# A change to a kernel

A Trainium2 kernel in raw Bass. Each change is traced through the code before it is run; then its result is given, and at the end why.

## The inputs

From the reference program:

~~~python
kernel_name = 'mk_conv_preact_d2_conv_nchw1024_r2_dc38d5'
_drawn_inputs = setup_inputs
def setup_inputs(seed: int=0):
    np.random.seed(seed)
    _w = jnp.asarray
    def _rec_inputs():
        import jax
        import jax.numpy as jnp
        _gk = jax.random.key(seed)
        x = -0.000125 + 0.9999 * jax.random.normal(jax.random.fold_in(_gk, 1), (8, 512, 32, 32), jnp.float32)
        return x
    x = _rec_inputs()
    def _L0_conv_setup():
        import jax, jax.numpy as jnp
        import numpy as np
        CS = 5
        PAD = CS // 2
        EPS = 1e-12
        key = jax.random.key(seed)
        k1, k2, k3 = jax.random.split(key, 3)
        B, C, H, W = (8, 512, 32, 32)
        OC, INC = (512, C + CS * CS)
        feature = jax.random.normal(k1, (B, C, H, W), dtype=jnp.float32)
        conv_w = jax.random.normal(k2, (OC, INC), dtype=jnp.float32) * 0.02
        conv_b = jax.random.normal(k3, (OC,), dtype=jnp.float32) * 0.02
        return {'feature': feature, 'conv_w': conv_w, 'conv_b': conv_b}
    _L0_conv_all = _L0_conv_setup()
    _L0_conv_in = {k: v for k, v in _L0_conv_all.items() if k in ('conv_w', 'conv_b')}
    del _L0_conv_all
    def _L1_conv_setup():
        import jax, jax.numpy as jnp
        import numpy as np
        K = 5
        PAD = K // 2
        EPS = 1e-12
        key = jax.random.key(seed)
        k1, k2, k3 = jax.random.split(key, 3)
        b, c, h, w = (8, 512, 32, 32)
        out_ch = 512
        feature = jax.random.normal(k1, (b, c, h, w), dtype=jnp.float32)
        conv_w = jax.random.normal(k2, (out_ch, c + K * K), dtype=jnp.float32) * 0.02
        conv_b = jax.random.normal(k3, (out_ch,), dtype=jnp.float32) * 0.02
        return {'feature': feature, 'conv_w': conv_w, 'conv_b': conv_b}
    _L1_conv_all = _L1_conv_setup()
    _L1_conv_in = {k: v for k, v in _L1_conv_all.items() if k in ('conv_w', 'conv_b')}
    del _L1_conv_all
    return {'x': x, 'L0_conv_conv_w': _L0_conv_in['conv_w'], 'L0_conv_conv_b': _L0_conv_in['conv_b'], 'L1_conv_conv_w': _L1_conv_in['conv_w'], 'L1_conv_conv_b': _L1_conv_in['conv_b']}
def setup_inputs(seed=0):
    import zlib
    import numpy as np
    out = dict(_drawn_inputs(seed))
    spreads = {}
    factors = {'L0_conv_conv_b': 4.569, 'L1_conv_conv_b': 4.788}
    for name, (base, spread) in spreads.items():
        noise = np.random.default_rng([zlib.crc32(name.encode()), seed]).standard_normal(out[name].shape)
        drawn = base * np.exp(spread * noise) if base else spread * noise
        out[name] = jnp.asarray(drawn.astype(out[name].dtype))
    for name, factor in factors.items():
        out[name] = (out[name] * factor).astype(out[name].dtype)
    return out
~~~

## The kernel

This version passes the check below.

~~~python
from contextlib import ExitStack
import concourse.bass as bass
from concourse import mybir
ALU = mybir.AluOpType
ACT = mybir.ActivationFunctionType
AX = mybir.AxisListType
F32 = mybir.dt.float32
F16 = mybir.dt.float16
I32 = mybir.dt.int32
P = 128
HALF = 512
BATCHES, LAYERS = 8, 2
UNITS = BATCHES * LAYERS
TEAM = 4
LAG = 2
RING = 4
XRING = 5
V_SCALE = 256.0
W_SCALE = 1024.0
def unit_layer(u):
    return u // TEAM % LAYERS
def unit_batch(u):
    return u // (LAYERS * TEAM) * TEAM + u % TEAM
ORDER = [(unit_layer(u), unit_batch(u)) for u in range(UNITS)]
assert sorted(ORDER) == [(l, b) for l in range(LAYERS) for b in range(BATCHES)]
def build(nc, x, w0, b0, w1, b1, out):
    B, C, HI, WI = x.shape
    PIX = HI * WI
    KT = C // P
    CI = w0.shape[1]
    S = 5
    R = S // 2
    NS = S * S
    GROUP = C // 32
    ROWS = P // WI
    BLOCKS = PIX // P
    BAND = (ROWS + 2 * R) * WI
    PAIRS = BLOCKS // 2
    REACH = 2 * R * WI + S
    CENTRE = R * WI + R
    SPAN = HALF // WI
    PW = WI + 2 * R
    PSZ = PW * (HI + 2 * R)
    BACK = 32
    NROWS = BACK + NS + 1
    MIR = (HI - 1) * PW + WI
    GPAD = 64
    GSZ = GPAD + BLOCKS * P * BAND + GPAD
    GROUPS = 2 * KT
    BN = 6
    assert (B, UNITS) == (BATCHES, B * LAYERS) and BAND * 2 == HALF
    weights = (w0, w1)
    biases = (b0, b1)
    x_v = x.rearrange("b (t p) h w -> b p t (h w)", p=P)
    out_v = out.rearrange("b (t p) h w -> b p t (h w)", p=P)
    ctx = ExitStack()
    with ctx:
        def sb(name, shape, dt):
            return ctx.enter_context(nc.sbuf_tensor(name, shape, dt))
        def ps(name, shape, dt):
            return ctx.enter_context(nc.psum_tensor(name, shape, dt))
        def sem(name):
            return ctx.enter_context(nc.semaphore(name))
        band_dram = nc.dram_tensor("band_dram", (2, GSZ), F32)
        rows_dram = nc.dram_tensor("rows_dram", (2, (NS + 1) * PSZ), F32)
        xs = sb("xs", [P, XRING, KT, PIX], F32)
        opnd = sb("opnd", [P, RING, 2, KT, PIX], F16)
        wh = sb("wh", [P, LAYERS, KT, C], F16)
        whh = sb("whh", [P, LAYERS, KT, C], F16)
        wl = sb("wl", [P, LAYERS, KT, C], F16)
        wvol = sb("wvol", [P, LAYERS, C], F16)
        vol = sb("vol", [P, 2, PIX], F16)
        v2 = sb("v2", [P, 2, PIX], F32)
        band = sb("band", [P, PAIRS, HALF], F32)
        skew = sb("skew", [P, BLOCKS, REACH], F32)
        nbr = sb("nbr", [P, BLOCKS, NROWS], F32)
        rows = sb("rows", [NROWS, PSZ], F32)
        mirror = sb("mirror", [NS, HI * PW], F32)
        rn_far = sb("rn_far", [NS, HI * PW], F32)
        rn_own = sb("rn_own", [NS, HI * PW], F32)
        act_out = sb("act_out", [P, 2, HALF], F32)
        ident = sb("ident", [P, P], F32)
        avg = sb("avg", [P, P], F32)
        stats = sb("stats", [P, KT, 2, BN], F32)
        mv = sb("mv", [P, KT, 2], F32)
        gmv = sb("gmv", [P, KT, 2], F32)
        gvar = sb("gvar", [P, KT], F32)
        gstd = sb("gstd", [P, KT], F32)
        grs = sb("grs", [P, KT], F32)
        gtmp = sb("gtmp", [P, KT], F32)
        affine = sb("affine", [P, 2, 2, KT], F32)
        nsq = sb("nsq", [P, BLOCKS], F32)
        nrm = sb("nrm", [P, BLOCKS], F32)
        rn0 = sb("rn0", [P, BLOCKS], F32)
        rtmp = sb("rtmp", [P, BLOCKS], F32)
        rn = sb("rn", [P, BLOCKS], F32)
        carrier = sb("carrier", [P, 16], F32)
        wmax = sb("wmax", [P, LAYERS, KT], F32)
        wup = sb("wup", [P, LAYERS, KT], F32)
        wdown = sb("wdown", [P, LAYERS, KT], F32)
        bias = sb("bias", [P, LAYERS, KT], F32)
        w_raw = [a[:, 0:KT * CI].rearrange("p (t n) -> p t n", t=KT) for a in (
            opnd[:, RING - 1, :, :, :].rearrange("p a t n -> p (a t n)").bitcast(F32),
            xs[:, XRING - 1, :, :].rearrange("p t n -> p (t n)"))]
        conv_ps = ps("conv_ps", [P, 4, HALF], F32)
        gram_ps = ps("gram_ps", [P, 2, HALF], F32)
        turn_ps = ps("turn_ps", [P, 2, HALF], F32)
        const_step = sem("const_step")
        pads_out = sem("pads_out")
        w_in = [sem(f"w_in{l}") for l in range(LAYERS)]
        x_in = [[sem(f"x_in{q}_{t}") for t in range(KT)] for q in range(XRING)]
        x_out = [sem(f"x_out{t}") for t in range(KT)]
        w_step = sem("w_step")
        w_scaled = sem("w_scaled")
        w_turned = sem("w_turned")
        w_high = sem("w_high")
        w_half = sem("w_half")
        w_low = sem("w_low")
        bn_step = sem("bn_step")
        group_avg = sem("group_avg")
        gn_step = sem("gn_step")
        gn_root = sem("gn_root")
        high = sem("high")
        twice = sem("twice")
        low = sem("low")
        gram = sem("gram")
        band_sb = sem("band_sb")
        band_out = sem("band_out")
        skew_in = sem("skew_in")
        rn_step = sem("rn_step")
        rn_root = sem("rn_root")
        turned = sem("turned")
        rows_v = sem("rows_v")
        rows_a = sem("rows_a")
        rows_out = sem("rows_out")
        mirror_in = sem("mirror_in")
        corr_step = sem("corr_step")
        vol_high = sem("vol_high")
        vol_low = sem("vol_low")
        conv = sem("conv")
        relu = sem("relu")
        x_sum = sem("x_sum")
        CONSTS = 11
        BN_STEPS = KT + KT + 2
        GN_STEPS = 11
        RN_STEPS = 8
        CORR_STEPS = 3
        W_STEPS = 5
        W_HIGHS = KT + 2
        W_LOWS = KT + 1
        def wait(eng, s, value):
            if not isinstance(value, int) or value > 0:
                eng.wait_ge(s, value)
        def ring_slot(b):
            return b % XRING
        def slots(eng, step):
            for k in range(-1, UNITS + LAG):
                step(k, k, 0)
        def valid(u):
            return 0 <= u < UNITS
        def corr():
            return rn_far[:, :].rearrange("s (h w) -> s h w", w=PW)[:, :, 0:WI]
        def image(a):
            return a.rearrange("p (h w) -> p h w", w=WI)
        def w_turned_at(l, n):
            return conv_ps[:, n, :] if l == 0 and n < KT else gram_ps[:, n % 2, :]
        FIRST_AT = lambda k0: 0 if k0 == 1 else 2
        V2_ON_POOL = (0, 1, 2, 3)
        AFFINE_AT = lambda k0: 0 if k0 > 1 else FIRST_AT(k0)
        NORM_AT = lambda k0: {0: 4, 1: 1}.get(k0, 2)
        TURN_LATE = (1, 2)
        VOL_AT = lambda k0: {1: 4, 2: 6, 3: 6}.get(k0, 1)
        def turned_in(k0, g):
            if k0 - 1 in TURN_LATE and g == 0:
                return k0 - 1
            return k0 if valid(k0) and k0 not in TURN_LATE and g == 5 else None
        W_AT = 3
        W1_SLOT = 4
        block = ctx.enter_context(nc.Block())
        @block.sync
        def _(sp):
            def load(b):
                for t in range(KT):
                    sp.dma_start(xs[:, ring_slot(b), t, :], x_v[b, :, t, :]).then_inc(x_in[ring_slot(b)][t], 16)
            def load_weights(l):
                sp.dma_start(w_raw[l], weights[l].rearrange("(t p) c -> p t c", p=P)).then_inc(w_in[l], 16)
                with nc.allow_non_contiguous_dma(reason="512 bias values, once"):
                    sp.dma_start(bias[:, l, :], biases[l].rearrange("(t p) -> p t", p=P)).then_inc(w_in[l], 16)
            load(0)
            load(1)
            for l in range(LAYERS):
                load_weights(l)
            sp.wait_ge(const_step, CONSTS)
            for q in range(2):
                sp.dma_start(band_dram[q:q + 1, 0:GPAD], rows[0:1, 0:GPAD]).then_inc(pads_out, 16)
                sp.dma_start(band_dram[q:q + 1, GSZ - GPAD:GSZ], rows[0:1, 0:GPAD]).then_inc(pads_out, 16)
            sp.wait_ge(pads_out, 64)
            sp.wait_ge(bn_step, BN_STEPS)
            load(2)
            def tile_out(u, t):
                b = unit_batch(u)
                sp.wait_ge(x_sum, GROUPS * u + 2 * t + 2)
                sp.dma_start(out_v[b, :, t, :], xs[:, ring_slot(b), t, :]).then_inc(x_out[t], 16)
            def tile_in(u, t):
                b = unit_batch(u) + XRING
                if b < BATCHES:
                    sp.wait_ge(x_out[t], 16 * (b - XRING + 1))
                    sp.dma_start(xs[:, ring_slot(b), t, :], x_v[b, :, t, :]).then_inc(x_in[ring_slot(b)][t], 16)
            def band_through_dram(k, q):
                for p in range(PAIRS):
                    sp.wait_ge(band_sb, PAIRS * k + p + 1)
                    dst = bass.AP(band_dram, q * GSZ + GPAD + 2 * p * P * BAND,
                                  [[BAND, P], [P * BAND, 2], [1, BAND]])
                    sp.dma_start(dst, band[:, p, :].rearrange("p (a n) -> p a n", a=2)).then_inc(band_out, 16)
                sp.wait_ge(band_out, 16 * PAIRS * (k + 1))
                src = bass.AP(band_dram, q * GSZ + GPAD - R, [[BAND + 1, P], [P * BAND, BLOCKS], [1, REACH]])
                sp.dma_start(skew[:, :, :], src).then_inc(skew_in, 16)
            def rows_to_dram(k, q):
                sp.wait_ge(rows_v, k + 1)
                sp.wait_ge(rows_a, k + 1)
                sp.dma_start(rows_dram[q:q + 1, :].rearrange("a (s n) -> (a s) n", s=NS + 1),
                             rows[BACK:NROWS, :]).then_inc(rows_out, 16)
            def views_from_dram(k, q):
                sp.wait_ge(rows_out, 16 * (k + 1))
                wait(sp, vol_high, 2 * k)
                wait(sp, vol_low, k)
                base = q * (NS + 1) * PSZ
                sp.dma_start(mirror[:, 0:MIR],
                             bass.AP(rows_dram, base, [[S * PSZ + 1, S], [PSZ + PW, S], [1, MIR]])
                             ).then_inc(mirror_in, 16)
                sp.dma_start(rn_far[:, 0:MIR],
                             bass.AP(rows_dram, base + NS * PSZ, [[1, S], [PW, S], [1, MIR]])
                             ).then_inc(mirror_in, 16)
                sp.dma_start(rn_own[:, 0:MIR],
                             bass.AP(rows_dram, base + NS * PSZ + R * PW + R, [[0, NS], [1, MIR]])
                             ).then_inc(mirror_in, 16)
            def step(k, k0, i):
                u = k0 - LAG
                finished = valid(u) and unit_layer(u) == 1
                left = valid(u - 1) and unit_layer(u - 1) == 1
                if valid(k0):
                    band_through_dram(k, k0 % 2)
                if k0 - 1 in TURN_LATE:
                    rows_to_dram(k0 - 1, (k0 - 1) % 2)
                    views_from_dram(k0 - 1, (k0 - 1) % 2)
                if k0 == 0:
                    sp.wait_ge(bn_step, 2 * BN_STEPS)
                    load(3)
                if k0 == W1_SLOT + 1:
                    sp.wait_ge(w_turned, LAYERS * (KT + 1))
                    load(4)
                if left:
                    for t in range(KT):
                        tile_in(u - 1, t)
                if finished:
                    tile_out(u, 0)
                    tile_out(u, 1)
                if valid(k0) and k0 not in TURN_LATE:
                    rows_to_dram(k, k0 % 2)
                    views_from_dram(k, k0 % 2)
                if finished:
                    for t in range(2, KT):
                        tile_out(u, t)
            slots(sp, step)
            for t in range(KT):
                sp.wait_ge(x_out[t], 16 * BATCHES)
        @block.gpsimd
        def _(pool):
            pool.memset(ident[:, :], 0.0).then_inc(const_step, 1)
            pool.memset(avg[:, :], 1.0 / GROUP).then_inc(const_step, 1)
            pool.wait_ge(const_step, 2)
            pool.affine_select(out=ident[:, :], in_=ident[:, :], compare_op=ALU.not_equal, fill=1.0, base=0,
                               pattern=[[-1, P]], channel_multiplier=1).then_inc(const_step, 1)
            avg_v = avg[:, :].rearrange("p (g c) -> p g c", c=GROUP)
            pool.affine_select(out=avg_v, in_=avg_v, compare_op=ALU.is_ge, fill=0.0, base=0,
                               pattern=[[-GROUP, P // GROUP], [0, GROUP]], channel_multiplier=1
                               ).then_inc(const_step, 1)
            pool.wait_ge(const_step, 4)
            pool.affine_select(out=avg_v, in_=avg_v, compare_op=ALU.is_ge, fill=0.0, base=GROUP - 1,
                               pattern=[[GROUP, P // GROUP], [0, GROUP]], channel_multiplier=-1
                               ).then_inc(const_step, 1)
            pool.memset(rows[:, :], 0.0).then_inc(const_step, 1)
            pool.memset(band[:, 0, 0:R * WI], 0.0).then_inc(const_step, 1)
            pool.memset(band[:, PAIRS - 1, HALF - R * WI:HALF], 0.0).then_inc(const_step, 1)
            pool.memset(vol[:, :, :], 0.0).then_inc(const_step, 1)
            pool.memset(wvol[:, :, :], 0.0).then_inc(const_step, 1)
            pool.memset(nbr[:, :, NS:BACK], 0.0).then_inc(const_step, 1)
            def scaled_weights(l):
                pool.wait_ge(w_step, W_STEPS * (l + 1))
                for m in range(KT):
                    last = pool.tensor_scalar(w_raw[l][:, m, :], w_raw[l][:, m, :], wup[:, l, m:m + 1], W_SCALE,
                                              ALU.mult, ALU.mult)
                last.then_inc(w_scaled, 1)
            def half_weights(l):
                for t in range(KT):
                    pool.wait_ge(w_high, W_HIGHS * l + t + 1)
                    pool.tensor_scalar(whh[:, l, t, :], wh[:, l, t, :], 0.5, 1.0, ALU.mult, ALU.mult
                                       ).then_inc(w_half, 1)
            def correlation(k):
                own = rows[0:NS, :].rearrange("s (h w) -> s h w", w=PW)[:, R:R + HI, R:R + WI]
                mir, far, near = (a[:, :].rearrange("s (h w) -> s h w", w=PW)[:, :, 0:WI]
                                  for a in (mirror, rn_far, rn_own))
                pool.wait_ge(mirror_in, 48 * (k + 1))
                pool.wait_ge(rows_v, k + 1)
                pool.wait_ge(rows_a, k + 1)
                pool.tensor_tensor(mir, mir, near, ALU.mult).then_inc(corr_step, 1)
                pool.tensor_tensor(far, own, far, ALU.mult).then_inc(corr_step, 1)
                pool.wait_ge(corr_step, CORR_STEPS * k + 2)
                pool.tensor_tensor(far, far, mir, ALU.add).then_inc(corr_step, 1)
            def double_tiles(u):
                pool.wait_ge(gn_step, GN_STEPS * (u + 1))
                for t in range(KT):
                    wait(pool, low, KT * u + t - 1)
                    pool.tensor_scalar(v2[:, t % 2, :], xs[:, ring_slot(unit_batch(u)), t, :],
                                       affine[:, 1, 0, t:t + 1], affine[:, 1, 1, t:t + 1], ALU.mult, ALU.add
                                       ).then_inc(twice, 1)
            def step(k, k0, i):
                if k0 == 0:
                    scaled_weights(0)
                if k0 + 1 in V2_ON_POOL:
                    double_tiles(k0 + 1)
                if k0 == 0:
                    half_weights(0)
                if k0 == W1_SLOT:
                    half_weights(1)
                if valid(k0) and k0 != 1:
                    if k0 == 2:
                        correlation(1)
                    correlation(k0)
                if k0 == W1_SLOT - 1:
                    scaled_weights(1)
            slots(pool, step)
        @block.tensor
        def _(pe):
            pe.wait_ge(const_step, CONSTS)
            def average(u):
                pe.wait_ge(bn_step, BN_STEPS * (u + 1))
                wait(pe, rows_v, u - 1)
                pe.matmul(turn_ps[:, 0, 0:2 * KT], avg[:, :], mv[:, :, :].rearrange("p t s -> p (t s)"),
                          start=True, stop=True).then_inc(group_avg, 1)
            def turn_weights(l, n):
                pe.wait_ge(w_scaled, l + 1)
                bank = w_turned_at(l, n)
                if l == 0 and n == KT:
                    pe.wait_ge(band_sb, PAIRS)
                if l == 1:
                    pe.wait_ge(band_sb, PAIRS * (W1_SLOT + 1))
                    pe.wait_ge(w_low, W_LOWS + max(n - 1, 0))
                for m in range(KT):
                    cols = slice(n * P, (n + 1) * P) if n < KT else slice(C, CI)
                    last = pe.transpose(bank[0:cols.stop - cols.start, m * P:(m + 1) * P],
                                        w_raw[l][:, m, cols], ident[:, :])
                last.then_inc(w_turned, 1)
            def channels(u, slot, l, g):
                m, n = g // 2, g % 2
                wait(pe, relu, GROUPS * u + g - 3)
                for t in range(KT):
                    for w, part in ((wh, 0), (wl, 0), (whh, 1)):
                        pe.matmul(conv_ps[:, g % 4, :], w[:, l, t, m * P:(m + 1) * P],
                                  opnd[:, slot, part, t, n * HALF:(n + 1) * HALF],
                                  start=(t == 0 and w is wh), stop=False)
            def volume(u, l, g):
                m, n = g // 2, g % 2
                pe.matmul(conv_ps[:, g % 4, :], wvol[0:96, l, m * P:(m + 1) * P],
                          vol[0:96, u % 2, n * HALF:(n + 1) * HALF], start=False, stop=True).then_inc(conv, 1)
            def step(k, k0, i):
                if valid(k0):
                    slot = k0 % RING
                    pe.wait_ge(high, KT * (k + 1))
                    pe.wait_ge(low, KT * (k + 1))
                    if k0 in (1, W1_SLOT + 1):
                        pe.wait_ge(w_low, W_LOWS * (1 if k0 == 1 else LAYERS))
                    for p in range(PAIRS):
                        wait(pe, band_sb, PAIRS * k + p - 1)
                        for j in range(2 * p, 2 * p + 2):
                            r0 = max(ROWS * j - R, 0)
                            r1 = min(ROWS * (j + 1) + R, HI)
                            at = (j % 2) * BAND + (r0 - (ROWS * j - R)) * WI
                            for t in range(KT):
                                for part in range(2):
                                    last = pe.matmul(gram_ps[:, p % 2, at:at + (r1 - r0) * WI],
                                                     opnd[:, slot, 0, t, j * P:(j + 1) * P],
                                                     opnd[:, slot, part, t, r0 * WI:r1 * WI],
                                                     start=(t == 0 and part == 0),
                                                     stop=(t == KT - 1 and part == 1))
                        last.then_inc(gram, 1)
                u = k0 - LAG
                if valid(u):
                    l = unit_layer(u)
                    slot = u % RING
                for g in range(GROUPS):
                    if valid(k0 + 1) and g == 2 and k0 != 1:
                        average(k + 1)
                    if k0 == 0 and g == 3:
                        for n in range(KT + 1):
                            turn_weights(0, n)
                    if k0 == 0 and g == 7:
                        pe.wait_ge(w_half, KT)
                        pe.wait_ge(w_low, KT)
                        for h in range(4):
                            channels(0, 0, 0, h)
                            if h == 2:
                                average(2)
                    if k0 == W1_SLOT and g >= W_AT:
                        turn_weights(1, g - W_AT)
                    v = turned_in(k0, g)
                    if v is not None:
                        pe.wait_ge(rn_step, RN_STEPS * (v + 1))
                        pe.wait_ge(gn_step, GN_STEPS * min(k0 + 1, UNITS - 1) + 1 if g else GN_STEPS * (k0 + 1))
                        for j in range(BLOCKS):
                            last = pe.transpose(turn_ps[0:NROWS, j * P // HALF, j * P % HALF:j * P % HALF + P],
                                                nbr[:, j, :], ident[:, :])
                        last.then_inc(turned, 1)
                    if not valid(u):
                        continue
                    if u == TEAM and g == 0:
                        pe.wait_ge(w_half, KT * LAYERS)
                        pe.wait_ge(w_low, W_LOWS * LAYERS)
                    if g == 0:
                        pe.wait_ge(vol_high, 2 * (u + 1))
                        pe.wait_ge(vol_low, u + 1)
                    if u == 0 and g == 0:
                        pe.wait_ge(w_low, W_LOWS)
                    if u > 0 or g >= 4:
                        channels(u, slot, l, g)
                    volume(u, l, g)
            slots(pe, step)
        @block.scalar
        def _(act):
            act.wait_ge(const_step, CONSTS)
            act.activation(carrier[:, 8:9], ident[:, 0:1], ACT.Sqrt)
            def high_weights(l, n):
                act.wait_ge(w_turned, (KT + 1) * l + n + 1)
                if n < KT:
                    act.activation(wh[:, l, n, :], w_turned_at(l, n), ACT.Copy).then_inc(w_high, 1)
                    return
                for at in (0, 32):
                    act.activation(wvol[at:at + NS, l, :], w_turned_at(l, n)[0:NS, :], ACT.Copy
                                   ).then_inc(w_high, 1)
            def deviations(u):
                act.wait_ge(gn_step, GN_STEPS * u + 4)
                act.activation(gstd[:, :], gvar[:, :], ACT.Sqrt).then_inc(gn_root, 1)
            def norm_tile(u, u0, i, t):
                xt = xs[:, ring_slot(unit_batch(u0)), t, :]
                act.activation(opnd[:, u0 % RING, 0, t, :], xt, ACT.Identity, bias=affine[:, 0, 1, t:t + 1],
                               scale=affine[:, 0, 0, t:t + 1]).then_inc(high, 1)
            def volume_high(u):
                act.wait_ge(corr_step, CORR_STEPS * (u + 1))
                wait(act, conv, GROUPS * (u - 1))
                for at in (0, 64):
                    act.activation(image(vol[at:at + NS, u % 2, :]), corr(), ACT.Copy, scale=V_SCALE / 2
                                   ).then_inc(vol_high, 1)
            def step(k, k0, i):
                u0 = u = k0 - LAG
                if k0 == 1:
                    deviations(2)
                    act.wait_ge(gn_step, GN_STEPS * 3)
                    for t in range(2):
                        norm_tile(2, 2, 0, t)
                for p in range(PAIRS):
                    if valid(k0):
                        act.wait_ge(gram, PAIRS * k + p + 1)
                        if p == 0:
                            wait(act, band_out, 16 * PAIRS * k)
                        a = R * WI if p == 0 else 0
                        z = HALF - (R * WI if p == PAIRS - 1 else 0)
                        act.activation(band[:, p, a:z], gram_ps[:, p % 2, a:z], ACT.Copy).then_inc(band_sb, 1)
                for g in range(GROUPS):
                    if g == VOL_AT(k0) and valid(k0 - 1):
                        volume_high(k0 - 1)
                    if k0 == W1_SLOT and g >= W_AT:
                        high_weights(1, g - W_AT)
                    if g == FIRST_AT(k0) and valid(k0 + 1) and k0 != 1:
                        deviations(k0 + 1)
                    if g == NORM_AT(k0) and valid(k0):
                        act.wait_ge(rn_step, RN_STEPS * k + 1)
                        act.activation(nrm[:, :], nsq[:, :], ACT.Sqrt).then_inc(rn_root, 1)
                    t = g - FIRST_AT(k0)
                    if (0 if k0 != 1 else 2) <= t < KT and valid(k0 + 1):
                        if t == 0:
                            act.wait_ge(gn_step, GN_STEPS * (k + 2))
                        if k0 + 1 == RING - 1:
                            act.wait_ge(w_turned, KT + 1)
                        norm_tile(k + 1, k0 + 1, i, t)
                    if k0 == 0 and g == 7:
                        for n in range(KT + 1):
                            high_weights(0, n)
                    v = turned_in(k0, g)
                    if v is not None:
                        act.wait_ge(turned, v + 1)
                        wait(act, rows_out, 16 * v)
                        wait(act, corr_step, CORR_STEPS * v)
                        inner = rows[:, :].rearrange("s (h w) -> s h w", w=PW)[:, R + SPAN:R + 2 * SPAN, R:R + WI]
                        act.activation(inner, turn_ps[0:NROWS, 1, :].rearrange("s (h w) -> s h w", w=WI),
                                       ACT.Copy).then_inc(rows_a, 1)
                    if valid(u0):
                        l = unit_layer(u0)
                        m = g // 2
                        act.wait_ge(conv, GROUPS * u + g + 1)
                        wait(act, x_sum, GROUPS * u + g - 1)
                        act.activation(act_out[:, g % 2, :], conv_ps[:, g % 4, :], ACT.Relu,
                                       bias=bias[:, l, m:m + 1], scale=wdown[:, l, m:m + 1]).then_inc(relu, 1)
            slots(act, step)
        @block.vector
        def _(dve):
            dve.wait_ge(const_step, CONSTS)
            def carry_dve(at):
                dve.memset(carrier[:, at:at + 1], 0.0)
            def unit_stats(k, k0, i):
                u, u0 = k + 1, k0 + 1
                b_0 = unit_batch(u0)
                slot = ring_slot(b_0)
                base = BN_STEPS * u
                if unit_layer(u0) == 1:
                    wait(dve, x_sum, GROUPS * (u - TEAM + 1))
                for t in range(KT):
                    if unit_layer(u0) == 0:
                        dve.wait_ge(x_in[slot][t], 16 * (b_0 // XRING + 1))
                    for h in range(2):
                        last = dve.bn_stats(stats[:, t, h, :], xs[:, slot, t, h * HALF:(h + 1) * HALF])
                    last.then_inc(bn_step, 1)
                if k0 >= 0:
                    dve.wait_ge(group_avg, u)
                wait(dve, bn_step, base + KT)
                for t in range(KT):
                    dve.bn_aggr(mv[:, t, :], stats[:, t, :, :].rearrange("p h s -> p (h s)")).then_inc(bn_step, 1)
                dve.wait_ge(bn_step, base + 2 * KT)
                dve.tensor_tensor(gtmp[:, :], mv[:, :, 0], mv[:, :, 0], ALU.mult).then_inc(bn_step, 1)
                dve.wait_ge(bn_step, base + 2 * KT + 1)
                dve.tensor_tensor(mv[:, :, 1], mv[:, :, 1], gtmp[:, :], ALU.add).then_inc(bn_step, 1)
            def unit_affine(k, k0):
                u = k + 1
                base = GN_STEPS * u
                dve.wait_ge(group_avg, u + 1)
                dve.tensor_copy(gmv[:, :, :].rearrange("p t s -> p (t s)"), turn_ps[:, 0, 0:2 * KT]
                                ).then_inc(gn_step, 1)
                dve.wait_ge(gn_step, base + 1)
                dve.tensor_tensor(gtmp[:, :], gmv[:, :, 0], gmv[:, :, 0], ALU.mult).then_inc(gn_step, 1)
                dve.wait_ge(gn_step, base + 2)
                dve.tensor_tensor(gvar[:, :], gmv[:, :, 1], gtmp[:, :], ALU.subtract).then_inc(gn_step, 1)
                dve.wait_ge(gn_step, base + 3)
                dve.tensor_scalar(gvar[:, :], gvar[:, :], 0.0, 1e-5, ALU.max, ALU.add).then_inc(gn_step, 1)
                dve.wait_ge(gn_root, u + 1)
                dve.reciprocal(grs[:, :], gstd[:, :]).then_inc(gn_step, 1)
                dve.wait_ge(gn_step, base + 5)
                dve.tensor_tensor(gtmp[:, :], grs[:, :], grs[:, :], ALU.mult).then_inc(gn_step, 1)
                dve.wait_ge(gn_step, base + 6)
                dve.tensor_tensor(gtmp[:, :], gtmp[:, :], gvar[:, :], ALU.mult).then_inc(gn_step, 1)
                dve.wait_ge(gn_step, base + 7)
                dve.tensor_scalar(gtmp[:, :], gtmp[:, :], -0.5, 1.5, ALU.mult, ALU.add).then_inc(gn_step, 1)
                dve.wait_ge(gn_step, base + 8)
                wait(dve, high, KT * u)
                dve.scalar_tensor_tensor(out=affine[:, 0, 0, :], in0=grs[:, :], scalar=V_SCALE, in1=gtmp[:, :],
                                         op0=ALU.mult, op1=ALU.mult).then_inc(gn_step, 1)
                dve.wait_ge(gn_step, base + 9)
                dve.scalar_tensor_tensor(out=affine[:, 0, 1, :], in0=gmv[:, :, 0], scalar=-1.0,
                                         in1=affine[:, 0, 0, :], op0=ALU.mult, op1=ALU.mult).then_inc(gn_step, 1)
                dve.wait_ge(gn_step, base + 10)
                dve.tensor_scalar(affine[:, 1, :, :], affine[:, 0, :, :], 2.0, None, ALU.mult).then_inc(gn_step, 1)
            def low_tile(k, k0, i, t):
                u, slot = k + 1, (k0 + 1) % RING
                dve.wait_ge(gn_step, GN_STEPS * (k + 2))
                if k0 + 1 not in V2_ON_POOL:
                    wait(dve, low, KT * u + t - 1)
                    dve.tensor_scalar(v2[:, t % 2, :], xs[:, ring_slot(unit_batch(k0 + 1)), t, :],
                                      affine[:, 1, 0, t:t + 1], affine[:, 1, 1, t:t + 1], ALU.mult, ALU.add
                                      ).then_inc(twice, 1)
                dve.wait_ge(high, KT * u + t + 1)
                dve.wait_ge(twice, KT * u + t + 1)
                dve.scalar_tensor_tensor(out=opnd[:, slot, 1, t, :], in0=opnd[:, slot, 0, t, :], scalar=-2.0,
                                         in1=v2[:, t % 2, :], op0=ALU.mult, op1=ALU.add).then_inc(low, 1)
            def volume_low(u):
                dve.wait_ge(vol_high, 2 * u + 1)
                dve.scalar_tensor_tensor(out=image(vol[32:32 + NS, u % 2, :]), in0=corr(), scalar=V_SCALE / 2,
                                         in1=image(vol[0:NS, u % 2, :]), op0=ALU.mult, op1=ALU.subtract).then_inc(vol_low, 1)
            def norms(k):
                base = RN_STEPS * k
                dve.wait_ge(skew_in, 16 * (k + 1))
                dve.tensor_scalar(nsq[:, :], skew[:, :, CENTRE], (V_SCALE * 1e-12) ** 2, None, ALU.max
                                  ).then_inc(rn_step, 1)
            def neighbours(k):
                base = RN_STEPS * k
                dve.wait_ge(rn_root, k + 1)
                dve.reciprocal(rn0[:, :], nrm[:, :]).then_inc(rn_step, 1)
                dve.wait_ge(rn_step, base + 2)
                dve.tensor_tensor(rtmp[:, :], rn0[:, :], rn0[:, :], ALU.mult).then_inc(rn_step, 1)
                dve.wait_ge(rn_step, base + 3)
                dve.tensor_tensor(rtmp[:, :], rtmp[:, :], nsq[:, :], ALU.mult).then_inc(rn_step, 1)
                dve.wait_ge(rn_step, base + 4)
                dve.tensor_scalar(rtmp[:, :], rtmp[:, :], -0.5, 1.5, ALU.mult, ALU.add).then_inc(rn_step, 1)
                dve.wait_ge(rn_step, base + 5)
                wait(dve, turned, k)
                dve.tensor_tensor(nbr[:, :, NROWS - 1], rn0[:, :], rtmp[:, :], ALU.mult).then_inc(rn_step, 1)
                dve.wait_ge(rn_step, base + 6)
                sk, n = skew[:, :, :], nbr[:, :, :]
                scale = bass.AP(n.tensor, n.offset + NROWS - 1, [list(n.ap[0]), [NROWS, BLOCKS], [0, S], [0, S]])
                for at, first, step_ in ((0, 0, 1), (BACK, REACH - 1, -1)):
                    src = bass.AP(sk.tensor, sk.offset + first,
                                  [list(sk.ap[0]), [REACH, BLOCKS], [step_, S], [step_ * WI, S]])
                    dst = bass.AP(n.tensor, n.offset + at, [list(n.ap[0]), [NROWS, BLOCKS], [S, S], [1, S]])
                    dve.tensor_tensor(dst, src, scale, ALU.mult).then_inc(rn_step, 1)
            def first_rows(k):
                dve.wait_ge(turned, k + 1)
                wait(dve, corr_step, CORR_STEPS * k)
                wait(dve, rows_out, 16 * k)
                inner = rows[:, :].rearrange("s (h w) -> s h w", w=PW)[:, R:R + SPAN, R:R + WI]
                dve.tensor_copy(inner, turn_ps[0:NROWS, 0, :].rearrange("s (h w) -> s h w", w=WI)
                                ).then_inc(rows_v, 1)
            def scale_weights(l):
                base = W_STEPS * l
                dve.wait_ge(w_in[l], 32)
                dve.tensor_reduce(wmax[:, l, :], w_raw[l], AX.X, ALU.max, apply_absolute_value=True
                                  ).then_inc(w_step, 1)
                dve.wait_ge(w_step, base + 1)
                dve.tensor_scalar(wmax[:, l, :], wmax[:, l, :], 2.0 ** -100, 2.0 ** 100, ALU.max, ALU.min
                                  ).then_inc(w_step, 1)
                dve.wait_ge(w_step, base + 2)
                bits = wmax[:, l, :].bitcast(I32)
                dve.tensor_scalar(bits, bits, 0x7F800000, None, ALU.bitwise_and).then_inc(w_step, 1)
                dve.wait_ge(w_step, base + 3)
                dve.reciprocal(wup[:, l, :], wmax[:, l, :]).then_inc(w_step, 1)
                dve.tensor_scalar(wdown[:, l, :], wmax[:, l, :], 1.0 / (W_SCALE * V_SCALE), None, ALU.mult
                                  ).then_inc(w_step, 1)
                dve.wait_ge(w_step, base + 4)
            def low_weights(l, n):
                if n < KT:
                    dve.wait_ge(w_high, W_HIGHS * l + n + 1)
                    dve.tensor_tensor(wl[:, l, n, :], w_turned_at(l, n), wh[:, l, n, :], ALU.subtract
                                      ).then_inc(w_low, 1)
                    return
                dve.wait_ge(w_high, W_HIGHS * (l + 1))
                dve.tensor_tensor(wvol[64:64 + NS, l, :], w_turned_at(l, n)[0:NS, :], wvol[0:NS, l, :],
                                  ALU.subtract).then_inc(w_low, 1)
            def step(k, k0, i):
                u0 = u = k0 - LAG
                if valid(k0 + 1):
                    unit_stats(k, k0, i)
                if k0 == 0:
                    scale_weights(0)
                if k0 == W1_SLOT - 1:
                    scale_weights(1)
                for g in range(GROUPS):
                    if k0 == W1_SLOT and g >= W_AT:
                        low_weights(1, g - W_AT)
                    v = turned_in(k0, g)
                    if v is not None:
                        first_rows(v)
                    if g == AFFINE_AT(k0) and valid(k0 + 1):
                        unit_affine(k, k0)
                    if g == NORM_AT(k0) and valid(k0):
                        norms(k)
                        neighbours(k)
                    if g == VOL_AT(k0) + 1 and valid(k0 - 1):
                        volume_low(k0 - 1)
                    t = g - FIRST_AT(k0)
                    if 0 <= t < KT and valid(k0 + 1):
                        low_tile(k, k0, i, t)
                    if k0 == 0 and g == 7:
                        for n in range(KT + 1):
                            low_weights(0, n)
                    if valid(u0):
                        m, n = g // 2, g % 2
                        xt = xs[:, ring_slot(unit_batch(u0)), m, n * HALF:(n + 1) * HALF]
                        dve.wait_ge(relu, GROUPS * u + g + 1)
                        dve.tensor_tensor(xt, xt, act_out[:, g % 2, :], ALU.add).then_inc(x_sum, 1)
            slots(dve, step)
_INS = ['x', 'L0_conv_conv_w', 'L0_conv_conv_b', 'L1_conv_conv_w', 'L1_conv_conv_b']
def kernel(**inputs):
    import numpy as _np
    import concourse.bacc as _bacc
    from concourse import mybir as _mybir
    from concourse.bass_utils import run_bass_kernel_spmd as _run
    nc = _bacc.Bacc("TRN2", target_bir_lowering=False, num_devices=1, dynamic_dma_scratch_size=1024)
    arrays, args = {}, []
    for name in _INS:
        a = _np.ascontiguousarray(inputs[name])
        arrays[f"in_{name}_dram"] = a
        args.append(nc.dram_tensor(f"in_{name}_dram", a.shape, _mybir.dt.from_np(a.dtype), kind="ExternalInput").ap())
    x = arrays["in_x_dram"]
    out = nc.dram_tensor("out_0_dram", x.shape, _mybir.dt.from_np(x.dtype), kind="ExternalOutput").ap()
    build(nc, *args, out)
    r = _run(nc, [arrays], core_ids=[0])
    return r.results[0]["out_0_dram"]
~~~

## The check

Each version is built for the chip and then run in the instruction-level simulator with its race detector on. The run must end, and the outputs must be finite and agree with the reference within bounds. A version can fail by a data race, a semaphore race, a deadlock, NaN or inf, wrong values, a read of memory that it has not written, or a refusal by the build. The simulator fills memory that was never written with NaN and refuses most reads of bytes that still belong to an earlier tile.

## Change 1, to the kernel above

~~~diff
--- before.py
+++ after.py
@@ -167,9 +167,9 @@
         FIRST_AT = lambda k0: 0 if k0 == 1 else 2
         V2_ON_POOL = (0, 1, 2, 3)
         AFFINE_AT = lambda k0: 0 if k0 > 1 else FIRST_AT(k0)
-        NORM_AT = lambda k0: {0: 4, 1: 1}.get(k0, 2)
+        NORM_AT = lambda k0: {0: 4, 1: 4, 2: 6}.get(k0, 2)
         TURN_LATE = (1, 2)
-        VOL_AT = lambda k0: {1: 4, 2: 6, 3: 6}.get(k0, 1)
+        VOL_AT = lambda k0: {1: 4, 2: 7, 3: 6}.get(k0, 1)
         def turned_in(k0, g):
             if k0 - 1 in TURN_LATE and g == 0:
                 return k0 - 1
@@ -650,7 +650,7 @@
                     if g == NORM_AT(k0) and valid(k0):
                         norms(k)
                         neighbours(k)
-                    if g == VOL_AT(k0) + 1 and valid(k0 - 1):
+                    if g == min(VOL_AT(k0) + 1, GROUPS - 1) and valid(k0 - 1):
                         volume_low(k0 - 1)
                     t = g - FIRST_AT(k0)
                     if 0 <= t < KT and valid(k0 + 1):
~~~

### Trace

1. The hunks in order.
 - `NORM_AT`: k0=1 moves from g=1 to g=4, and k0=2 moves from g=2 to g=6. It places `norms`/`neighbours` on the vector queue and the `nrm` Sqrt on the scalar queue. It touches, among others, skew, nsq, nrm, nbr, rn_step, rn_root.
 - `VOL_AT`: k0=2 moves from 6 to 7. It places `volume_high(1)` on scalar and `volume_low(1)` on vector.
 - The vector condition becomes `min(VOL_AT+1, 7)`, so `volume_low(1)` sits at g=7 of slot 2. Other slots give 2, 5 and 7 as before.

2. Who consumes norms(1)? `turned_in(k0, 0)` gives v=k0-1 for TURN_LATE, so unit 1's transposes run at slot 2 g=0 and wait `rn_step >= 16`. norms(1) and neighbours(1) at slot 1 g=4 precede slot 2 on vector. Scalar issues the Sqrt at slot 1 g=4. Both are before the consumer in queue order. Unit 2's turn is at slot 3 g=0 and waits `rn_step >= 24`; norms(2) is at slot 2 g=6, also earlier.

3. Slot 1 on vector: unit_stats(2) for k=1 means u=2. u=k0-LAG=-1 is invalid, so there are no x_sum adds. FIRST_AT(1)=0, AFFINE_AT(1)=0. At g=0: unit_affine(1) then low_tile t=0; g=1..3 low tiles; g=4 norms(1). In the old order norms came at g=1, between low tiles. At g=5 comes volume_low(0).

4. Slot 1 on scalar: the prelude has deviations(2), two norm tiles, then gram copies; g=2,3 norm tiles; g=4 first `volume_high(0)` (the VOL test precedes the NORM test), then the Sqrt. `volume_high(0)` waits corr_step>=3. Pool does correlation(0) in slot 0 after double_tiles(1), half_weights(0). It needs mirror_in>=48, from the sync queue at the end of slot 0. Does any of that require norms(1)? rows_v(0) and rows_a(0) come in slot 0 g=5, `turned` 1. No dependency on norms(1).

5. Vector at slot 1 g=4: norms(1) waits skew_in>=32; neighbours waits rn_root>=2, from scalar after volume_high(0). corr(0) depends on slot 0 work only. half_weights(0) needs w_high, issued by scalar at slot 0 g=7, earlier. No loop. `wait(dve, turned, 1)` is met in slot 0.

6. Slot 2 on tensor: grams for unit 2 need low/high 12, which slot 1 supplies. u=0. At g=0 the turn of v=1 comes first: rn_step>=16, `GN_STEPS*(k0+1)`=33, three affines done by slot 1. Then vol_high>=2, vol_low>=1, supplied by slot 1 g=4/5. At g=2 average(3) needs bn_step 40, at vector's slot start, and rows_v>=2.

7. Slot 2 on vector: unit_stats(3) waits group_avg>=3, given by average(2) in tensor slot 0 g=7. Then g=0: first_rows(1), then unit_affine(2), i.e. unit 3, waiting group_avg>=4. Average(3) sits at tensor g=2, after channels/volume g=0,1. Those use relu waits g-3, met. Unit_affine also needs gn_root 4: scalar deviations(3) at g=2, after relus 0 and 1, which need x_sum only at g-1<=0. Unchanged there. low tiles fall at g=2..5.

8. Slot 2 g=6: does scalar Sqrt(2) precede anything vector needs first? Scalar g=6: Sqrt waits rn_step>=17, which is base 16 plus 1, by norms(2). Vector reaches g=6 after x_sum g=5, needing relu g=5 from scalar, issued before. Vector's neighbours wait rn_root>=3, issued at scalar g=6 before its relu 6. No cycle. norms(2) waits skew_in>=48 from the sync queue: band_through_dram(2) is first in slot 2. Fine.

9. Is skew or nsq overwritten early? Skew load for k=3 waits band_out>=16*PAIRS*4, and band copies at slot 3 need gram of slot 3. Does that follow norms(2) and neighbours(2) reads? Tensor grams in slot 3 wait low>=16, whose last increment is low_tile t=3 at slot 2 g=5 on vector. Formerly norms(2) at g=2 preceded this; now it follows at g=6. So what else orders skew(3) after neighbours(2)?

10. Scalar band copies of slot 3 come after scalar's slot 2 g=7 relu, in scalar FIFO. Scalar g=6 Sqrt needed norms(2)'s increment only. Scalar g=7: conv 8, `x_sum >= 6`, i.e. group 5's add, on vector before neighbours(2). `volume_high(1)` waits corr_step 6 only. So band_sb for slot 3 has no wait following the last neighbours multiply (rn_step 24). Tensor's slot 3 grams precede its g=0 rn_step wait. Sync: does slot 3 wait elsewhere? band_through_dram(3) is first; the preceding slot 2 rows_to_dram(1) waits unit 1 rows, mirrors. tile_out invalid. Nothing.

11. Slot 1 likewise: skew(2) requires low 12 at vector g=3, now before norms(1) at g=4. Scalar's slot 1 Sqrt waits rn_step 9 only; slot 2 band copies need no rn_step 16. Sync between: `load(3)` in slot 0. Skew(2) has no wait on neighbours(1) reads. So the DMA write is unordered against them; formerly neighbours preceded low_tile t=1, whose semaphore carried the order.

12. The riskiest new access is skew: a single buffer whose release rode on `low`. The move breaks this at two slots; the detector should report the write-after-read race. No deadlock found; values in practice may survive by timing.

Verdict before the run: it fails with a data race (chance of passing: 6 in 100).

### Result

The version failed with a data race.

~~~text
RaceCondition: Single-core race (core 0)
WRITE(skew) without proper synchronization with prior op READ(skew) which is DVE instruction #113, but this WRITE is only synchronized with DVE instructions through #107. The current op is SDMA packets on HWDGE queue of SP (qSPDynamicHW) engines 0,1,2,3,4,5,6,7,8,9,10,11,12,13,14,15 (#42 on engine 0).
Prior Instruction I-4941 : DVE TensorTensor wait:S[rn_step]>=14 out=[dt.float32@nbr_set:[[464, 128], [58, 8], [1, 25]]] in=[dt.float32@skew_set:[[1064, 128], [133, 8], [1, 5], [32, 5]], dt.float32@nbr_set+57:[[464, 128], [58, 8], [0, 5], [0, 5]]] op=AluOpType.mult  update:S[rn_step]++1
Current Instruction I-116 :  SP DMACopy wait:S[band_out]>=192 out=[dt.float32@skew_set:[[1064, 128], [133, 8], [1, 133]]] in=[dt.float32@band_dram_set+62:[[257, 128], [32768, 8], [1, 133]]] queue=qSPDynamicHW mode=Copy oob_is_err=True cce_op=AluOpType.bypass single_packet=False ant_dge_precooked=True  update:S[skew_in]+=16
~~~

## Trying a fix

Steps 10 and 11 found this fault. The write is the `skew` load of k=2 (`band_out` >=192 = 16*PAIRS*3). The read is the first multiply of neighbours(1) (`rn_step` >=14 = 8+6). SP needs rn_step 16 before that load, and 24 before the next slot's.

~~~diff
--- before.py
+++ after.py
@@ -214,4 +214,5 @@
                     sp.dma_start(dst, band[:, p, :].rearrange("p (a n) -> p a n", a=2)).then_inc(band_out, 16)
                 sp.wait_ge(band_out, 16 * PAIRS * (k + 1))
+                wait(sp, rn_step, RN_STEPS * k)
                 src = bass.AP(band_dram, q * GSZ + GPAD - R, [[BAND + 1, P], [P * BAND, BLOCKS], [1, REACH]])
                 sp.dma_start(skew[:, :, :], src).then_inc(skew_in, 16)
~~~

Eight increments per unit end with the second neighbour multiply, so RN_STEPS * k covers every read of the previous skew. The new risk is a deadlock. Neighbours(1) is at vector slot 1 and neighbours(2) at slot 2, and neither needs anything that SP issues after the blocked load. The waits on nbr, nsq and nrm still hold after the move. No buffer grows; a second hidden race is the remaining doubt. Chance of passing: 90 in 100.

The patched version passed the check.

The run confirms the order at both moved slots and no deadlock; the patched version was not run on a chip. It cures the fault and keeps the whole change. It gives up only an overlap: SP's queue, and the `skew` load with it, is held until the previous unit's two neighbour multiplies are complete. A wait on scalar before a slot's first band copy would also carry the order.

## Why change 1 failed

The rule comes from the Trainium skill's overview: engines synchronize only through semaphores, and unsynced access to the same memory is a real hazard.

Before the change, `neighbours` stood ahead of a low tile on the vector queue. The next grams' wait on `low` therefore carried its reads on through `gram`, `band_sb` and `band_out` to the reload.

On a chip the order is truly missing. Grams, copies and the band stores to DRAM come before the write, so whether it would overtake the read is unclear (not run).

The trace in hindsight. Step 11 decided it, reaching the reported pair and the surviving `rn_step` 9 edge; step 9 raised the question.

Three steps have false words. Step 7's "after channels/volume g=0,1": for u=0 tensor issues only `volume` at g=0..3 of slot 2, since unit 0's `channels` 0 to 3 run in slot 0 at g=7. Step 10's "waits unit 1 rows, mirrors": sync waits no `mirror_in`; slot 2 waits `rows_v`, `rows_a`, `rows_out`, `vol_high` 2 and `vol_low` 1. Step 11's "Sync between: `load(3)` in slot 0": that load is issued before skew(1)'s slot. The rows and views of unit 0 are also issued at the end of slot 0, before skew(1). Between skew(1) and skew(2) the sync queue only waits for `band_sb`, stores the bands of slot 2 and waits for `band_out`; none of these waits follows the multiplies of `neighbours(1)`. None alters the finding.

The second exposure, skew(3) against `neighbours(2)`, is not named by the message; the same line in the patched version closes it. That version's pass also settles the deadlock doubts of steps 4 to 8 for the moved order.

To carry over. When work is moved later on an engine's queue, check whether a semaphore incremented by an instruction that it used to precede was releasing a buffer that it reads or writes. Here `low` guarded `skew` only while `neighbours` preceded the last low tile.
